# A change to a kernel

A Trainium2 kernel in Tile. Each change is traced through the code before it is run; then its result is given, and at the end why.

## The inputs

From the reference program:

~~~python
kernel_name = 'mk_prb_d2_jaxref_r4_18b752'
~~~

The reference program's inputs, by name, type and shape:

~~~text
L0_attn_x: float32 [8, 512, 256]
L0_attn_W_DKV: float32 [256, 64]
L0_attn_W_UK: float32 [64, 256]
L0_attn_W_UV: float32 [64, 256]
L0_attn_W_UQ: float32 [256, 256]
L0_attn_W_O: float32 [256, 256]
L0_ffn_w1_w: float32 [1024, 256]
L0_ffn_w1_s: float32 [1024]
L0_ffn_w2_w: float32 [1024, 256]
L0_ffn_w2_s: float32 [1024]
L0_ffn_h1_w: float32 [1024, 1024]
L0_ffn_h1_s: float32 [1024]
L0_ffn_h2_w: float32 [1024, 1024]
L0_ffn_h2_s: float32 [1024]
L0_ffn_w3_w: float32 [256, 1024]
L0_ffn_w3_s: float32 [256]
L1_attn_Wqkv: float32 [768, 256]
L1_attn_Wout: float32 [256, 256]
L1_attn_Wpos: float32 [16, 4]
L1_attn_coeffs: float32 [4, 101]
L1_ffn_controller: float32 [256, 16, 4]
L1_ffn_f1: float32 [256, 16, 4, 64]
L1_ffn_f2: float32 [16, 4, 64, 256]
L1_ffn_bias: float32 [16, 4, 64]
~~~

## The kernel

This version passes the check below. Parts that the changes do not touch are left out, as marked.

~~~python
from collections import deque
from contextlib import ExitStack
import numpy as np
import concourse.bass as bass
import concourse.tile as tile
from concourse import mybir
from concourse._compat import with_exitstack
from concourse.masks import make_identity
F32 = mybir.dt.float32
F32R = mybir.dt.float32r
I32 = mybir.dt.int32
BF16 = mybir.dt.bfloat16
# ... lines 13 to 15 left out
PSUM = bass.MemoryType.PSUM
DRAM = bass.MemoryType.DRAM
P = 128
B, S, D = 8, 512, 256
NT = B * S // P
TPB = S // P
H, HD = 16, 16
LAT = 64
HID = 1024
NO = HID // P
NTAP, NFILT, RES = 101, 4, 128
ES, ESZ, NE = 64, 64, 16
SKEW = 896
BIG = 1e30
EPS = 1e-5
C_GM = 0
C_TIE = 8
C_REV = 24
C_CAUSAL = 152
C_ALL = 664
def shape_constants():
    p = np.arange(P)
    c = np.zeros((P, C_ALL), np.float32)
    c[:, C_GM : C_GM + 8] = (p // NE)[:, None] == np.arange(8)[None, :]
    c[:, C_TIE : C_TIE + NE] = np.float32(1e-6) * (np.arange(NE, dtype=np.float32) * np.float32(1.0 / (NE - 1)))
    c[:, C_REV : C_REV + P] = np.eye(P)[::-1]
    c[:, C_CAUSAL : C_CAUSAL + S] = np.where(np.arange(S)[None, :] - 384 > p[:, None], BIG, 0.0)
    proto = np.arange(RES, dtype=np.float32) * np.float32(1.0 / (RES - 1))
    dist = np.abs(np.arange(2 * S - 1) - (S - 1)).astype(np.float32) / np.float32(S - 1)
    idx = np.clip(np.round(dist * np.float32(RES - 1)).astype(np.int32), 0, RES - 1)
    at = idx[None, :] - np.arange(NTAP)[:, None]
    ramp = np.zeros((NTAP, 2 * S), np.float32)
    ramp[:, : 2 * S - 1] = np.where(at >= 0, proto[np.maximum(at, 0)], 0.0)
    return c, ramp
@with_exitstack
def block_kernel(ctx: ExitStack, tc: tile.TileContext, a: dict, out: bass.AP):
    nc = tc.nc
    cpool = ctx.enter_context(tc.tile_pool(name="const", bufs=1))
    dram = ctx.enter_context(tc.tile_pool(name="dram", bufs=1, space=DRAM))
    turn = [0]
    def evacuate(dst, src):
        turn[0] ^= 1
        if turn[0]:
            nc.vector.tensor_copy(dst, src)
# ... lines 60 to 68 stand in the diff
    x2d = dram.tile([B * S, D], F32, name="x2d")
    xnd = dram.tile([B * P, 2 * S], F32, name="xnd")
    cst = cpool.tile([P, C_ALL], F32, name="cst")
    nc.scalar.dma_start(cst, a["cst"])
    ident = cpool.tile([P, P], F32, name="ident")
    make_identity(nc, ident)
    def load_k(pool, name, width, eng, k=D):
        t = pool.tile([P, k // P, width], F32, name=name)
        eng.dma_start(t, a[name].rearrange("(k p) n -> p k n", p=P))
# ... lines 78 to 83 stand in the diff
    def norm_steps(layer, b, pool):
        for t in range(TPB):
# ... lines 86 to 108 stand in the diff
            pass
    def transpose_steps(srcs, dst, psum, tag, evacuate):
        for i in range(0, len(srcs), 2):
            ps = psum.tile([P, 2, 2, P], F32, tag=tag, name="xT_ps")
            for j in range(2):
                for d in range(2):
                    nc.tensor.transpose(ps[:, d, j, :], srcs[i + j][:, d * P : (d + 1) * P], ident)
            yield
            evacuate(
                dst[:, :, i * P : (i + 2) * P],
                ps.rearrange("p d j q -> p d (j q)"),
            )
# ... lines 121 to 133 stand in the diff
        mybir.EngineType.Activation,
# ... lines 135 to 148 stand in the diff
            self.work = pool("aw", 2)
            self.pts = pool("pts", 3)
            self.prp = pool("prep", 2)
            self.cnp = pool("cn", cn_bufs)
            self.stacks = []
            for i in range(stacks):
                qs = self.fixed.tile([P, 4, S], F32R, name=f"qs{i}")
                ks = self.fixed.tile([P, 4, S], F32R, name=f"ks{i}")
                self.stacks.append((qs, ks))
            self.vst = []
            for i in range(2 if causal else 1):
                self.vst.append(self.fixed.tile([P, 4, TPB, 4, 2 * HD], F32, name=f"vst{i}"))
            self.qd = {b: dram.tile([2 * D, S], F32, name=f"qd{int(causal)}{b}") for b in range(B)}
            self.kd = {b: dram.tile([2 * D, S], F32, name=f"kd{int(causal)}{b}") for b in range(B)}
            self.vd = {b: dram.tile([P, 4 * S], F32, name=f"vd{int(causal)}{b}") for b in range(B)}
# ... lines 164 to 169 stand in the diff
            nc.gpsimd.memset(ks[64:, :, :].bitcast(F32), 0.0)
# ... lines 171 to 178 stand in the diff
        def leave_v(self, b):
            nc.sync.dma_start(self.vd[b], self.vst[b % len(self.vst)].rearrange("p g j r e -> p (g j r e)"))
        def load(self, t):
            if t >= len(self.order):
                return
            b, g = self.order[t]
            if 0 < t < len(self.stacks):
                self.clear(t)
            qs, ks = self.stacks[t % len(self.stacks)]
            rows = slice(g * 8 * HD, (g + 1) * 8 * HD)
            q = self.qd[b][rows, :].rearrange("(r p) t -> p r t", p=2 * HD)
            k = self.kd[b][rows, :].rearrange("(r p) t -> p r t", p=2 * HD)
            for i in range(2):
                nc.sync.dma_start(qs[32 * i : 32 * i + 32].bitcast(F32), q)
            nc.sync.dma_start(ks[0:32].bitcast(F32), k)
            nc.sync.dma_start(ks[32:48].bitcast(F32), k[16:32])
            nc.sync.dma_start(ks[48:64].bitcast(F32), k[0:16])
            v = self.work.tile([P, TPB, 4, 2 * HD], F32, tag="v", name="v", bufs=len(self.stacks) + 1)
            nc.sync.dma_start(v.rearrange("p j r e -> p (j r e)"), self.vd[b][:, g * S : (g + 1) * S])
            least = self.work.tile([P, TPB, 4], F32, tag="least", name="least", bufs=3)
            self.jobs[t] = {"qs": qs, "ks": ks, "v": v, "least": least, "p": {}}
        def first(self, s, r):
            t, c = divmod(s, 4)
# ... lines 202 to 213 stand in the diff
                rhs=job["ks"][:ROW_M, r, :n],
                start=True,
                stop=True,
            )
            if self.causal:
                add = cst[:, C_CAUSAL + 384 - c * P : C_CAUSAL + S]
            else:
                add = self.bias_of(self.order[t][1], r, c)
            junk = self.work.tile([P, S], F32, tag="junk", name="junk")
            nc.vector.tensor_tensor_reduce(
                junk[:, :width], ps[:, :width], add, 1.0, 3e38, ALU.add, ALU.min, job["least"][:, c, r : r + 1]
            )
        def maxima(self, t):
            job = self.jobs[t]
            parts = self.work.tile([P, TPB, 2, 4], F32R, tag="parts", name="parts")
# ... lines 229 to 241 stand in the diff
                    job["qs"][ROW_M + part : ROW_M + part + 1].bitcast(F32), rows[4 * part : 4 * part + 4, :].bitcast(F32)
                )
            yield
        def second(self, n, r):
            t, j = divmod(n, 4)
            job = self.jobs[t]
            lo = j * P if self.causal else 0
            base = min(lo, 256)
            if r == 0:
                job["p"][j] = self.pts.tile([P, 4, S], F32, tag="pt", name="pt")
            pt = job["p"][j]
            pair = base == 256
            if not pair or r % 2 == 0:
                job["t"] = self.ps_t.tile([P, S], F32, tag="t", name="t_ps")
            ps = job["t"]
            at = 256 * (1 - r % 2) if pair else 0
            nc.tensor.matmul(
                ps[:, base - at : S - at],
                lhsT=job["ks"][:, r, j * P : (j + 1) * P],
                rhs=job["qs"][:, r, base:],
# ... lines 262 to 264 left out
            if not self.causal:
                nc.vector.tensor_tensor(pt[:, r, :], ps, self.bias_of(self.order[t][1], r, j), ALU.add)
                nc.scalar.activation(pt[:, r, :], pt[:, r, :], AF.Exp, scale=-1.0)
            elif not pair:
                nc.scalar.activation(pt[:, r, lo:], ps[:, lo:], AF.Exp, scale=-1.0)
            elif r % 2:
                nc.scalar.activation(
                    pt[:, r - 1 : r + 1, lo:],
                    ps.rearrange("p (r q) -> p r q", r=2)[:, :, lo - 256 :],
# ... lines 274 to 276 left out
            if self.causal and r == 3:
                nc.gpsimd.affine_select(
                    out=pt[:, :, lo : lo + P],
                    in_=pt[:, :, lo : lo + P],
# ... lines 281 to 286 left out
        def weigh(self, n):
            t, j = divmod(n, 4)
            job = self.jobs[t]
            lo = j * P if self.causal else 0
            if j == 0:
                job["ctx"] = self.ps_c.tile([P, S], F32, tag="c", name="ctx_ps")
            for r in range(4):
                nc.tensor.matmul(
                    job["ctx"][32 * r : 32 * r + 32, lo:],
                    lhsT=job["v"][:, j, r, :],
                    rhs=job["p"][j][:, r, lo:],
# ... lines 298 to 311 stand in the diff
            yield True
            by_head = tp.rearrange("p c (r e) -> p c r e", e=2 * HD)
            inv = self.work.tile([P, TPB, 4], F32, tag="inv", name="inv")
            nc.vector.reciprocal(inv, by_head[:, :, :, HD])
            if b not in self.cn:
                self.cn[b] = self.cnp.tile([P, TPB, D], F32, tag="cn", name="cn")
            nc.vector.tensor_tensor(
                self.cn[b][:, :, g * 4 * HD : (g + 1) * 4 * HD].rearrange("p c (r e) -> p c r e", e=HD),
                by_head[:, :, :, :HD],
                inv.unsqueeze(3).to_broadcast([P, TPB, 4, HD]),
                ALU.mult,
            )
# ... lines 324 to 329 stand in the diff
                ps = self.ps_m.tile([P, S], F32, tag="m", name="ct_ps")
                for c in range(TPB):
                    nc.tensor.transpose(ps[:, c * P : (c + 1) * P], cn[:, c, d * P : (d + 1) * P], ident)
# ... lines 333 to 338 stand in the diff
                    for d in range(2):
                        nc.tensor.matmul(
                            ps[:, i, :],
                            lhsT=cnT[:, d, (c + i) * P : (c + i + 1) * P],
                            rhs=self.w_out[:, d, :],
                            start=(d == 0),
                            stop=(d == 1),
                        )
                yield True
                nc.vector.tensor_add(x[b][:, c : c + 2, :], x[b][:, c : c + 2, :], ps)
                yield
            self.done(b)
        def run(self, extra):
            jobs = len(self.order)
            behind, urgent, held = deque(), deque(), [None]
            def advance(queue, n=1):
                for _ in range(n):
                    while queue:
                        try:
                            next(queue[0])
                            break
                        except StopIteration:
                            queue.popleft()
            def close():
                while held[0] or urgent or behind:
                    queue = held[0] or urgent or behind
                    try:
                        held[0] = queue if next(queue[0]) else None
                        return
# ... lines 368 to 385 stand in the diff
                        self.first(s, r)
                    if 0 <= n < 4 * jobs:
                        self.second(n, r)
# ... lines 389 to 409 stand in the diff
        scales = {}
        for name in ("s1", "s2", "sh1", "sh2"):
            scales[name] = wpool.tile([P, NO], F32, name=name)
            nc.gpsimd.dma_start(scales[name], a[name])
        s3 = wpool.tile([P, D], F32, name="s3")
        nc.gpsimd.dma_start(s3, a["s3"].partition_broadcast(P))
        ffw = (("w1T", D, HID), ("w2T", D, HID), ("h1T", HID, HID), ("h2T", HID, HID), ("w3T", HID, D))
        copied = {n: dram.tile([k, w], F32, name=f"{n}_c") for n, k, w in ffw}
        somed = dram.tile([P, 1], I32, name="somed")
        flag = wpool.tile([1, 1], I32, name="flag")
        def look_at_weights(pool):
            bits = pool.tile([P, HID], I32, name="bits")
# ... lines 422 to 434 stand in the diff
            some = pool.tile([P, 1], I32, name="some")
            nc.vector.tensor_single_scalar(bits, bits, 4095, ALU.bitwise_and)
            nc.vector.tensor_reduce(some, bits, AX.X, ALU.max)
            nc.sync.dma_start(somed, some)
            row = pool.tile([1, P], I32, name="row")
            nc.sync.dma_start(row, somed.rearrange("p o -> o p"))
            yield
            nc.vector.tensor_reduce(flag, row, AX.X, ALU.max)
            yield
        with ExitStack() as st:
            qkvw = st.enter_context(tc.tile_pool(name="qkvw", bufs=1))
            wdkv = load_k(qkvw, "wdkv", LAT, nc.scalar)
            wuq = load_k(qkvw, "wuq", D, nc.scalar)
            wuk = qkvw.tile([LAT, D], F32, name="wuk")
            nc.scalar.dma_start(wuk, a["wuk"])
# ... lines 450 to 456 stand in the diff
            nc.gpsimd.dma_start(coef, a["coeffs"])
            wpos = sp.tile([NFILT, H], F32, name="wpos")
            nc.gpsimd.dma_start(wpos, a["wposT"])
            def bias_by_distance():
                t_ps = att.ps_m.tile([NTAP, H], F32, tag="m", name="t_ps")
                nc.tensor.matmul(t_ps, lhsT=coef, rhs=wpos, start=True, stop=True)
                yield
                taps = sp.tile([NTAP, H], F32, name="taps")
                nc.vector.tensor_scalar_mul(taps, t_ps, -1.0)
                yield
                for i in range(2):
                    half = slice(i * S, (i + 1) * S)
                    ramp = sp.tile([NTAP, S], F32, tag="ramp", name="ramp")
                    nc.gpsimd.dma_start(ramp, a["ramp"][:, half])
                    vb_ps = att.ps_m.tile([H, S], F32, tag="m", name="vb_ps")
                    nc.tensor.matmul(vb_ps, lhsT=taps, rhs=ramp, start=True, stop=True)
                    yield
                    vb = sp.tile([H, S], F32, tag="vb", name="vb")
                    evacuate(vb, vb_ps)
                    nc.gpsimd.dma_start(vbias[:, half], vb)
# ... lines 477 to 494 stand in the diff
                ckv = pool.tile([LAT, S], F32, tag="ckv", name="ckv")
                yield
                evacuate(ckv, c_ps)
                yield
                yield from project(
                    pool, psum, "m", lambda k, m: wuq[:, k, m * P : (m + 1) * P], lambda k: xnT[:, k, :], 2, 2,
                    lambda m, ps: split(pool, ps, -(HD**-0.5), att.qd[b][2 * m * P : 2 * (m + 1) * P, :]),
                )
                yield from project(
                    pool, psum, "m", lambda k, m: wuk[:, m * P : (m + 1) * P], lambda k: ckv, 1, 2,
                    lambda m, ps: split(pool, ps, 1.0, att.kd[b][2 * m * P : 2 * (m + 1) * P, :]),
                )
                for t in range(0, TPB, 2):
                    v_ps = psum.tile([P, 2, D], F32, tag="m", name="v_ps")
                    for j in range(2):
                        nc.tensor.matmul(
                            v_ps[:, j, :], lhsT=ckv[:, (t + j) * P : (t + j + 1) * P], rhs=wuv, start=True, stop=True
                        )
                    yield
                    att.keep_v(b, t, v_ps)
                    yield
# ... lines 516 to 537 stand in the diff
                wp = st.enter_context(tc.tile_pool(name="ffm", bufs=1))
                xin = st.enter_context(tc.tile_pool(name="ffx", bufs=2))
                hid = st.enter_context(tc.tile_pool(name="hid", bufs=2))
                tmp = st.enter_context(tc.tile_pool(name="fft", bufs=2))
                ps_f = st.enter_context(tc.tile_pool(name="ps_f", bufs=6, space=PSUM))
                ps_o = st.enter_context(tc.tile_pool(name="ps_o", bufs=2, space=PSUM))
                xT = {}
                def fetch(b):
                    xT[b] = xin.tile([P, 2, S], F32, tag="xT", name="xT")
                    nc.sync.dma_start(xT[b].rearrange("p k n -> p (k n)"), xnd[b * P : (b + 1) * P, :])
                    fetch_x(xin, b, x1d)
                fetch(0)
                ws = {}
                for n, k, w in ffw:
                    ws[n] = wp.tile([P, k // P, w], WT, name=f"{n}_m")
                    src = (copied[n] if fast else a[n]).rearrange("(k p) n -> p k n", p=P)
                    dst = ws[n].bitcast(F32) if fast else ws[n]
                    for q in range(0, k // P, 2):
                        nc.sync.dma_start(dst[:, q : q + 2, :], src[:, q : q + 2, :])
                def parts(t, k, value):
# ... lines 558 to 560 left out
                    nc.vector.tensor_tensor(t[1][:, k, :], value, t[0][:, k, :].bitcast(F32), ALU.subtract)
# ... lines 562 to 565 left out
                def product(ps, pairs):
                    for i, (l, r) in enumerate(pairs):
                        nc.tensor.matmul(ps, lhsT=l, rhs=r, start=(i == 0), stop=(i == len(pairs) - 1))
                for b in range(B):
# ... lines 570 to 575 left out
                    if b + 1 < B:
# ... lines 577 to 580 left out
                    for o in range(NO):
                        cols = slice(o * P, (o + 1) * P)
                        gate = ps_f.tile([P, S], F32, tag="f", name="gate")
                        product(gate, [(ws["w1T"][:, k, cols], p[:, k, :]) for k in range(2) for p in xs])
                        val = ps_f.tile([P, S], F32, tag="f", name="val")
                        product(val, [(ws["w2T"][:, k, cols], p[:, k, :]) for k in range(2) for p in xs])
# ... lines 587 to 589 left out
                        nc.vector.scalar_tensor_tensor(hf, val, scales["s2"][:, o : o + 1], sg, ALU.mult, ALU.mult)
                        parts(ha, o, hf)
                    for w, sc in (("h1T", "sh1"), ("h2T", "sh2")):
                        hb = hidden(NO)
                        for o in range(NO):
                            cols = slice(o * P, (o + 1) * P)
                            ps = ps_f.tile([P, S], F32, tag="f", name="hid_ps")
                            product(ps, [(ws[w][:, k, cols], p[:, k, :]) for k in range(NO) for p in ha])
# ... lines 598 to 601 left out
                    for t in range(TPB):
                        rows = slice(t * P, (t + 1) * P)
                        ps = ps_o.tile([P, D], F32, tag="o", name="ffo")
                        product(ps, [(p[:, k, rows], ws["w3T"][:, k, :]) for k in range(NO) for p in ha])
                        y = tmp.tile([P, D], F32, tag="y", name="y")
                        nc.vector.tensor_mul(y, s3, ps)
                        nc.vector.tensor_add(x[b][:, t, :], x[b][:, t, :], y)
                    norm_stats(1, b, tmp)
                    leave_x(b, x2d)
        differ = nc.values_load(flag[0:1, 0:1], min_val=0, max_val=4095)
        with tc.If(differ == 0) as arm:
            feed_forward(True)
        with arm.Else():
            feed_forward(False)
    x3d = dram.tile([B * S, D], F32, name="x3d")
# ... lines 617 to 661 stand in the diff
                    psum,
                    "m",
                    lambda k, m: wqkv[:, k, kind * D + m * P : kind * D + (m + 1) * P],
                    lambda k: xt[:, k, :],
                    2,
                    2,
                    lambda m, ps: split(pool, ps, scale, dst[b][2 * m * P : 2 * (m + 1) * P, :]),
                )
            for t in range(0, TPB, 2):
                v_ps = psum.tile([P, 2, D], F32, tag="m", name="v_ps")
                for j in range(2):
                    for k in range(2):
                        nc.tensor.matmul(
                            v_ps[:, j, :],
                            lhsT=xt[:, k, (t + j) * P : (t + j + 1) * P],
                            rhs=wqkv[:, k, 2 * D : 3 * D],
                            start=(k == 0),
# ... lines 679 to 707 stand in the diff
    NG = 64
    TT = 8
    NQ = 4
    QS = ES // NQ
    with ExitStack() as st:
        fpool = st.enter_context(tc.tile_pool(name="experts", bufs=1))
        xpool = st.enter_context(tc.tile_pool(name="x", bufs=B))
        work = st.enter_context(tc.tile_pool(name="mw", bufs=2))
        one = st.enter_context(tc.tile_pool(name="mw1", bufs=1))
        ps_a = st.enter_context(tc.tile_pool(name="ps_a", bufs=2, space=PSUM))
        ps_b = st.enter_context(tc.tile_pool(name="ps_b", bufs=6, space=PSUM))
# ... lines 719 to 722 left out
        for qd in range(NQ):
# ... lines 724 to 727 left out
            f1.append(t1)
            t2 = fpool.tile([P, QS // 2, D], F32, tag=f"f2_{qd}", name=f"f2_{qd}")
# ... lines 730 to 732 left out
            f2.append(t2)
        def tok(ch, tt):
            return ch * 2 + tt // TPB, tt % TPB
        def route(ch):
            perm_ps = ps_a.tile([P, TT, ES], F32, tag="a", name="perm_ps")
            for i in range(2):
                xt = one.tile([P, 2, S], F32, tag="xt", name="xt")
                transpose_tiles([xn1[2 * ch + i][:, t, :] for t in range(TPB)], xt, ps_a, "a")
# ... lines 741 to 745 left out
                lg = work.tile([ES, S // NE, NE], F32, tag="lg", name="lg")
                nc.vector.tensor_tensor(
                    lg,
                    l_ps.rearrange("p (g t) -> p g t", t=NE),
                    cst[:ES, C_TIE : C_TIE + NE].unsqueeze(1).to_broadcast([ES, S // NE, NE]),
                    ALU.add,
                )
                top = work.tile([ES, S // NE], F32, tag="top", name="top")
                nc.vector.tensor_reduce(top, lg, AX.X, ALU.max)
                won = work.tile([ES, S // NE, NE], F32, tag="won", name="won")
# ... lines 756 to 759 left out
                for t in range(TPB):
                    nc.tensor.transpose(
                        perm_ps[:, i * TPB + t, :], wf[:, t * P : (t + 1) * P], ident[:ES, :ES]
                    )
            perm = work.tile([P, TT, ES], F32, tag="perm", name="perm")
            evacuate(perm, perm_ps)
            return perm
        def gather(ch, qd, perm):
            sel = work.tile([P, 2, QS, NG], F32, tag="sel", name="sel")
            permT = work.tile([P, TT, P], F32, tag="permT", name="permT")
            for t0 in range(0, TT, 4):
                pt_ps = ps_a.tile([P, 4, P], F32, tag="a", name="pmT_ps")
                for t1 in range(t0, t0 + 4, 2):
                    g_ps = ps_b.tile([P, 2, 2, P], F32, tag="b", name="g_ps")
                    for j in range(2):
                        tt = t1 + j
                        b, t = tok(ch, tt)
                        bd = work.tile([P, 8, QS], F32, tag="bd", name="bd", bufs=4)
                        nc.gpsimd.tensor_tensor(
                            bd,
                            perm[:, tt, qd * QS : (qd + 1) * QS].unsqueeze(1).to_broadcast([P, 8, QS]),
                            cst[:, C_GM : C_GM + 8].unsqueeze(2).to_broadcast([P, 8, QS]),
                            ALU.mult,
# ... lines 783 to 799 left out
        def up(qd, sel):
# ... lines 801 to 811 left out
            inner = work.tile([P, QS // 2, NG], F32, tag="inner", name="inner")
            for r in range(QS // 2):
                nc.scalar.activation(
# ... lines 815 to 817 left out
                    bias=fbias[:, qd * (QS // 2) + r : qd * (QS // 2) + r + 1],
                )
            return inner
        def combine(ch, qd, inner, permT):
            down = work.tile([P, 2, NG, QS], F32, tag="down", name="down")
            for d in range(2):
                d_ps = [ps_b.tile([P, QS // 2, NG], F32, tag="b", name="d_ps") for _ in range(2)]
# ... lines 825 to 838 left out
            for t1 in range(0, TT, 2):
                i_ps = ps_b.tile([P, 2, D], F32, tag="b", name="i_ps")
# ... lines 841 to 847 left out
                rows = work.tile([P, 2, D], F32, tag="rows", name="rows")
                evacuate(rows, i_ps)
                y_ps = ps_b.tile([P, 2, D], F32, tag="b", name="y_ps")
                for j in range(2):
                    nc.tensor.matmul(y_ps[:, j, :], lhsT=permT[:, t1 + j, :], rhs=rows[:, j, :], start=True, stop=True)
# ... lines 853 to 861 left out
        for b in range(B):
            xn1[b] = fpool.tile([P, TPB, D], F32, tag=f"xn{b}", name=f"xn1_{b}")
            nc.sync.dma_start(xn1[b], xn1d[b * S : (b + 1) * S, :].rearrange("(t p) d -> p t d", p=P))
            fetch_x(xpool, b, x3d)
        perms = {0: route(0)}
        sel, permT = gather(0, 0, perms[0])
        for i, (ch, qd) in enumerate(units):
# ... lines 869 to 876 left out
def kernel(**inputs):
    import concourse.bacc as _bacc
    from concourse.bass_utils import run_bass_kernel_spmd as _run
    i = {k: np.asarray(v) for k, v in inputs.items()}
    def columns(v):
        return v.reshape(-1, P).T
    cst, ramp = shape_constants()
    laid = {
        "x": i["L0_attn_x"].reshape(B * S, D),
# ... lines 886 to 889 left out
        "wo": i["L0_attn_W_O"],
# ... lines 891 to 904 left out
        "ctrl": i["L1_ffn_controller"].reshape(D, ES),
        "f1": i["L1_ffn_f1"].reshape(D, ES * ESZ),
        "f2": i["L1_ffn_f2"].reshape(ES * ESZ, D),
        "fbias": columns(i["L1_ffn_bias"].reshape(-1)),
        "cst": cst,
# ... lines 910 to 913 left out
    for name, v in laid.items():
        v = np.ascontiguousarray(v)
        arrays[f"in_{name}"] = v
        args[name] = nc.dram_tensor(f"in_{name}", v.shape, mybir.dt.from_np(v.dtype), kind="ExternalInput").ap()
    out = nc.dram_tensor("out_0", (B * S, D), F32, kind="ExternalOutput").ap()
# ... lines 919 to 921 left out
    return r.results[0]["out_0"].reshape(B, S, D)
~~~

## The check

Each version is built for the chip and then run in the instruction-level simulator with its race detector on. The run must end, and the outputs must be finite and agree with the reference within bounds. A version can fail by a data race, a semaphore race, a deadlock, NaN or inf, wrong values, a read of memory that it has not written, or a refusal by the build. The simulator fills memory that was never written with NaN and refuses most reads of bytes that still belong to an earlier tile. Tile gives a tile its slot at its first write; tiles of one tag take their slots in the order in which the code first writes them, while other ready work may be reordered; a deadlock over slots is found when the kernel is built.

## Change 1, to the kernel above

~~~diff
--- before.py
+++ after.py
@@ -60,9 +60,9 @@
         else:
             nc.scalar.copy(dst, src)
     x = {}
-    def fetch_x(pool, b, src):
-        x[b] = pool.tile([P, TPB, D], F32, tag="x", name="x")
-        nc.sync.dma_start(x[b], src[b * S : (b + 1) * S, :].rearrange("(t p) d -> p t d", p=P))
+    def fetch_x(pool, b, src, tag="x", to=x):
+        to[b] = pool.tile([P, TPB, D], F32, tag=tag, name="x")
+        nc.sync.dma_start(to[b], src[b * S : (b + 1) * S, :].rearrange("(t p) d -> p t d", p=P))
     def leave_x(b, dst):
         nc.sync.dma_start(dst[b * S : (b + 1) * S, :].rearrange("(t p) d -> p t d", p=P), x[b])
     x1d = dram.tile([B * S, D], F32, name="x1d")
@@ -78,6 +78,8 @@
         return t
     mv = cpool.tile([P, 2, NT, 2], F32, name="mv")
     rstd = cpool.tile([P, 2, NT], F32, name="rstd")
+    power = cpool.tile([P, TPB], F32, name="power")
+    nc.gpsimd.memset(power, -0.5)
     def norm_stats(layer, b, pool):
         for _ in norm_steps(layer, b, pool):
             pass
@@ -86,23 +88,23 @@
             st = pool.tile([P, 6], F32, tag="bn", name="bn")
             nc.vector.bn_stats(st, x[b][:, t, :])
             nc.vector.bn_aggr(mv[:, layer, b * TPB + t, :], st)
+            if t % 2:
+                yield
         ve = pool.tile([P, TPB], F32, tag="ve", name="ve")
         nc.vector.tensor_scalar_add(ve, mv[:, layer, b * TPB : (b + 1) * TPB, 1], EPS)
-        sd = pool.tile([P, TPB], F32, tag="sd", name="sd")
-        yield
-        nc.scalar.activation(sd, ve, AF.Sqrt)
         yield
         r0 = pool.tile([P, TPB], F32, tag="r0", name="r0")
-        nc.vector.reciprocal(r0, sd)
+        nc.gpsimd.tensor_tensor(r0, ve, power, ALU.pow)
+        yield
         r2 = pool.tile([P, TPB], F32, tag="r2", name="r2")
         nc.vector.tensor_mul(r2, r0, r0)
         nc.vector.tensor_mul(r2, r2, ve)
         nc.vector.tensor_scalar(r2, r2, -0.5, 1.5, ALU.mult, ALU.add)
         nc.vector.tensor_mul(rstd[:, layer, b * TPB : (b + 1) * TPB], r0, r2)
-    def normalise(layer, b, t, dst):
+    def normalise(layer, b, t, dst, src=None):
         i = b * TPB + t
         nc.vector.tensor_scalar(
-            dst, x[b][:, t, :], mv[:, layer, i, 0:1], rstd[:, layer, i : i + 1], ALU.subtract, ALU.mult
+            dst, (x[b] if src is None else src)[:, t, :], mv[:, layer, i, 0:1], rstd[:, layer, i : i + 1], ALU.subtract, ALU.mult
         )
     def transpose_tiles(srcs, dst, psum, tag):
         for _ in transpose_steps(srcs, dst, psum, tag, evacuate):
@@ -121,13 +123,14 @@
             yield
     ROW_M = 96
     def split(pool, ps, scale, dst):
+        rows = dst.rearrange("(h l i) t -> l h i t", l=2, i=HD)
         hi = pool.tile([P, S], F32R, tag="hi", name="hi")
         nc.scalar.activation(hi, ps, AF.Copy, scale=scale)
+        nc.sync.dma_start(rows[0], hi.bitcast(F32))
+        yield
         lo = pool.tile([P, S], F32R, tag="lo", name="lo")
         nc.vector.scalar_tensor_tensor(lo, ps, scale, hi.bitcast(F32), ALU.mult, ALU.subtract)
-        rows = dst.rearrange("(h l i) t -> l h i t", l=2, i=HD)
-        for part, t in enumerate((hi, lo)):
-            nc.sync.dma_start(rows[part], t.bitcast(F32))
+        nc.sync.dma_start(rows[1], lo.bitcast(F32))
     ORDERED = {
         mybir.EngineType.PE,
         mybir.EngineType.DVE,
@@ -135,14 +138,18 @@
         mybir.EngineType.Pool,
         mybir.EngineType.SP,
     }
+    def pause():
+        for _ in range(2):
+            yield
     class Attention:
         def __init__(self, st, causal, order, lag, stacks, bias_of, w_out, fetch, done, cn_bufs):
+            self.eager = not causal
             self.late = 3 if causal else 1
             self.causal, self.order, self.lag, self.bias_of = causal, order, lag, bias_of
             self.w_out, self.fetch, self.done = w_out, fetch, done
             pool = lambda name, bufs, **k: st.enter_context(tc.tile_pool(name=name, bufs=bufs, **k))
-            self.ps_s = pool("ps_s", 2, space=PSUM)
-            self.ps_t = pool("ps_t", 3, space=PSUM)
+            self.ps_s = pool("ps_s", 3 if causal else 2, space=PSUM)
+            self.ps_t = pool("ps_t", 2 if causal else 3, space=PSUM)
             self.ps_c = pool("ps_c", 1, space=PSUM)
             self.ps_m = pool("ps_m", 2, space=PSUM)
             self.fixed = pool("stacks", 1)
@@ -164,6 +171,7 @@
             self.jobs = {}
             self.cn = {}
             self.tasks = deque()
+            self.spare = deque()
         def clear(self, i):
             qs, ks = self.stacks[i]
             nc.gpsimd.memset(qs[64:, :, :].bitcast(F32), 0.0)
@@ -171,8 +179,8 @@
             nc.gpsimd.memset(ks[ROW_M : ROW_M + 2, :, :].bitcast(F32), -1.0)
             if i < len(self.vst):
                 nc.gpsimd.memset(self.vst[i], 1.0)
-        def keep_v(self, b, t, v_ps):
-            nc.vector.tensor_copy(
+        def keep_v(self, b, t, v_ps, copy=nc.vector.tensor_copy):
+            copy(
                 self.vst[b % len(self.vst)][:, :, t : t + 2, :, :HD].rearrange("p g j r e -> p j g r e"),
                 v_ps.rearrange("p j (g r e) -> p j g r e", g=4, e=HD),
             )
@@ -202,12 +210,7 @@
             job = self.jobs[t]
             width = (c + 1) * P if self.causal else S
             n = max(width, 256)
-            if n == 256:
-                if r % 2 == 0:
-                    job["s"] = self.ps_s.tile([P, S], F32, tag="s", name="s_ps")
-                ps = job["s"][:, r % 2 * n : r % 2 * n + n]
-            else:
-                ps = self.ps_s.tile([P, S], F32, tag="s", name="s_ps")
+            ps = self.ps_s.tile([P, S], F32, tag="s", name="s_ps")
             nc.tensor.matmul(
                 ps[:, :n],
                 lhsT=job["qs"][:ROW_M, r, c * P : (c + 1) * P],
@@ -229,13 +232,14 @@
             nc.vector.tensor_copy(parts[:, :, 0, :], job["least"])
             nc.vector.tensor_tensor(parts[:, :, 1, :], job["least"], parts[:, :, 0, :].bitcast(F32), ALU.subtract)
             yield
+            yield from pause()
             ps = self.ps_m.tile([8, S], F32, tag="m", name="m_ps")
             for c in range(TPB):
                 nc.tensor.transpose(
                     ps[:, c * P : (c + 1) * P], parts[:, c].rearrange("p l r -> p (l r)").bitcast(F32), ident
                 )
             yield True
-            rows = self.work.tile([8, S], F32R, tag="rows", name="rows")
+            rows = self.work.tile([8, S], F32R, tag="rows", name="rows", bufs=1)
             nc.scalar.copy(rows, ps)
             for part in range(2):
                 nc.sync.dma_start(
@@ -298,14 +302,15 @@
                     start=(j == 0),
                     stop=(j == 3),
                 )
-        def finish(self, t):
+        def take(self, t):
+            cx = self.work.tile([P, S], F32, tag="cx", name="cx")
+            nc.scalar.copy(cx, self.jobs.pop(t)["ctx"])
+            return self.finish(t, cx)
+        def finish(self, t, cx):
             b, g = self.order[t]
             if g == 3 and self.fetch is not None:
                 self.fetch(b)
-            cx = self.work.tile([P, S], F32, tag="cx", name="cx")
-            nc.scalar.copy(cx, self.jobs[t]["ctx"])
-            del self.jobs[t]
-            yield
+            yield from pause()
             tp = self.ps_m.tile([P, TPB, P], F32, tag="m", name="tp_ps")
             for c in range(TPB):
                 nc.tensor.transpose(tp[:, c, :], cx[:, c * P : (c + 1) * P], ident)
@@ -324,6 +329,7 @@
             yield
             if g < 3:
                 return
+            yield from pause()
             cn = self.cn.pop(b)
             cnT = self.work.tile([P, 2, S], F32, tag="cnT", name="cnT", bufs=1)
             for d in range(2):
@@ -333,6 +339,7 @@
                 yield True
                 nc.scalar.copy(cnT[:, d, :], ps)
                 yield
+            yield from pause()
             for c in range(0, TPB, 2):
                 ps = self.ps_m.tile([P, 2, D], F32, tag="m", name="o_ps")
                 for i in range(2):
@@ -368,18 +375,20 @@
                     except StopIteration:
                         queue.popleft()
                         held[0] = None
+            extra(-1)
+            advance(self.tasks, 6)
             self.clear(0)
-            for task in extra(-1):
-                for _ in task:
-                    pass
+            while self.tasks:
+                advance(self.tasks)
             self.load(0)
             for n in range(-self.lag, 4 * jobs + 1):
                 s = n + self.lag
                 if s < 4 * jobs and s % 4 == 0:
-                    while self.tasks:
-                        advance(self.tasks)
-                    self.tasks.extend(extra(s // 4))
-                if s < 4 * jobs and s % 4 == 2:
+                    extra(s // 4)
+                if s < 4 * jobs and s % 4 == (0 if self.causal else 2):
+                    if s // 4 % 4 == 3:
+                        while self.tasks:
+                            advance(self.tasks)
                     self.load(s // 4 + 1)
                 for r in range(4):
                     if s < 4 * jobs:
@@ -389,21 +398,27 @@
                     if r == self.late and 0 <= n - 1 < 4 * jobs:
                         self.weigh(n - 1)
                         if n % 4 == 0:
-                            behind.append(self.finish(n // 4 - 1))
+                            behind.append(self.take(n // 4 - 1))
                     close()
-                    advance(self.tasks)
+                    if self.eager:
+                        advance(self.spare)
+                        advance(self.tasks)
+                    else:
+                        advance(self.tasks or self.spare)
                 if s < 4 * jobs and s % 4 == 3:
                     urgent.append(self.maxima(s // 4))
             while behind or urgent:
                 close()
+            while self.spare:
+                advance(self.spare)
     def project(pool, psum, tag, lhs_of, rhs_of, nk, n_chunks, keep):
         for m in range(n_chunks):
             ps = psum.tile([P, S], F32, tag=tag, name="proj_ps")
             for k in range(nk):
                 nc.tensor.matmul(ps, lhsT=lhs_of(k, m), rhs=rhs_of(k), start=(k == 0), stop=(k == nk - 1))
-            yield None
-            keep(m, ps)
-            yield None
+            yield
+            yield from keep(m, ps)
+            yield
     vbias = dram.tile([H, 2 * S], F32, name="vbias")
     with ExitStack() as layer0:
         wpool = layer0.enter_context(tc.tile_pool(name="ffw", bufs=1))
@@ -422,13 +437,14 @@
             nc.vector.memset(bits, 0)
             behind = None
             for n, k, w in ffw:
-                nc.sync.dma_start(copied[n], a[n])
                 rows = HID // w
                 for r in range(0, k // P, rows):
                     st = pool.tile([P, rows, w], F32, tag="st", name="st", bufs=2)
-                    nc.sync.dma_start(st, a[n][r * P : (r + rows) * P, :].rearrange("(k p) n -> p k n", p=P))
+                    at = slice(r * P, (r + rows) * P)
                     if behind is not None:
                         nc.vector.tensor_tensor(bits, bits, behind, ALU.bitwise_or)
+                    nc.sync.dma_start(st, a[n][at, :].rearrange("(k p) n -> p k n", p=P))
+                    nc.sync.dma_start(copied[n][at, :], a[n][at, :])
                     behind = st.rearrange("p k n -> p (k n)").bitcast(I32)
                     yield
             nc.vector.tensor_tensor(bits, bits, behind, ALU.bitwise_or)
@@ -450,7 +466,7 @@
             wuv = qkvw.tile([LAT, D], F32, name="wuv")
             nc.scalar.dma_start(wuv, a["wuv"])
             wo = load_k(qkvw, "wo", D, nc.scalar)
-            xpool = st.enter_context(tc.tile_pool(name="x0", bufs=3))
+            xpool = st.enter_context(tc.tile_pool(name="x0", bufs=4))
             sp = st.enter_context(tc.tile_pool(name="setup", bufs=1))
             looks = look_at_weights(sp)
             coef = sp.tile([NFILT, NTAP], F32, name="coef")
@@ -477,18 +493,18 @@
                     yield
             def prep0(b):
                 pool, psum = att.prp, att.ps_m
-                fetch_x(xpool, b, a["x"])
-                yield
                 yield from norm_steps(0, b, pool)
                 xn = [pool.tile([P, D], F32, tag="xn", name="xn", bufs=4) for _ in range(TPB)]
                 for t in range(TPB):
                     normalise(0, b, t, xn[t])
                     if t % 2:
                         yield
+                yield from pause()
                 xnT = pool.tile([P, 2, S], F32, tag="xnT", name="xnT")
                 for i in range(0, TPB, 2):
                     yield from transpose_steps(xn[i : i + 2], xnT[:, :, i * P : (i + 2) * P], psum, "m", evacuate)
                 nc.sync.dma_start(xnd[b * P : (b + 1) * P, :], xnT.rearrange("p k n -> p (k n)"))
+                yield from pause()
                 c_ps = psum.tile([LAT, S], F32, tag="m", name="c_ps")
                 for k in range(2):
                     nc.tensor.matmul(c_ps, lhsT=wdkv[:, k, :], rhs=xnT[:, k, :], start=(k == 0), stop=(k == 1))
@@ -516,22 +532,24 @@
                 att.leave_v(b)
             def extra0(t):
                 if t < 0:
-                    return [prep0(0)]
-                more = []
+                    fetch_x(xpool, 0, a["x"])
+                    fetch_x(xpool, 1, a["x"])
+                    att.tasks.append(prep0(0))
+                    return
                 if t % 4 == 0 and t // 4 + 1 < B:
-                    more.append(prep0(t // 4 + 1))
-                if t == 2:
-                    more.append(bias_by_distance())
+                    att.tasks.append(prep0(t // 4 + 1))
+                if t % 4 == 3 and t // 4 + 2 < B:
+                    fetch_x(xpool, t // 4 + 2, a["x"])
+                if t == 3:
+                    att.spare.append(bias_by_distance())
                 if t % 4:
-                    more.append(next(looks, None) for _ in range(1 + (t > 16)))
-                return more
+                    next(looks, None)
             att = Attention(
-                st, True, [(b, g) for b in range(B) for g in range(4)], 8, 4, None, wo, None, lambda b: leave_x(b, x1d), 2
+                st, True, [(b, g) for b in range(B) for g in range(4)], 7, 4, None, wo, None, lambda b: leave_x(b, x1d), 2
             )
             with tc.manual_schedule(engines=ORDERED):
                 att.run(extra0)
-                for _ in looks:
-                    raise RuntimeError("weights left unseen")
+                assert next(looks, None) is None
         def feed_forward(fast):
             WT = F32R if fast else F32
             with ExitStack() as st:
@@ -617,45 +635,48 @@
     xn1d = dram.tile([B * S, D], F32, name="xn1d")
     with ExitStack() as st:
         lpool = st.enter_context(tc.tile_pool(name="l1", bufs=1))
-        xpool = st.enter_context(tc.tile_pool(name="x1", bufs=2))
-        bpool = st.enter_context(tc.tile_pool(name="bias", bufs=2))
-        skp = st.enter_context(tc.tile_pool(name="skew", bufs=1))
+        xpool = st.enter_context(tc.tile_pool(name="x1", bufs=1))
+        bpool = st.enter_context(tc.tile_pool(name="bias", bufs=1))
         wqkv = load_k(lpool, "wqkvT", 3 * D, nc.scalar)
         wout = load_k(lpool, "woutT", D, nc.scalar)
         bias = {}
-        def build_bias(g):
-            bias[g] = []
-            for r in range(4):
-                h = 4 * g + r
-                sk = skp.tile([P, SKEW], F32, tag="sk", name="sk")
-                row = vbias[h : h + 1, 0:1]
-                nc.sync.dma_start(sk, bass.AP(row.tensor, row.offset, [[1, P], [1, SKEW]]))
-                t = bpool.tile([P, SKEW], F32, tag=f"bias{r}", name=f"bias{r}")
-                bias[g].append(t)
-                for i in range(2):
-                    cols = slice(i * (SKEW // 2), (i + 1) * (SKEW // 2))
-                    ps = att1.ps_m.tile([P, SKEW // 2], F32, tag="m", name="b_ps")
-                    nc.tensor.matmul(ps, lhsT=cst[:, C_REV : C_REV + P], rhs=sk[:, cols], start=True, stop=True)
-                    yield
-                    nc.scalar.copy(t[:, cols], ps)
-                    yield
+        def build_bias(heads):
+            w = SKEW // 2
+            halves = [(h, i) for h in heads for i in range(2)]
+            skewed = deque()
+            def read(h, i):
+                sk = bpool.tile([P, w], F32, tag="sk", name="sk", bufs=3)
+                row = vbias[h : h + 1, i * w : i * w + 1]
+                nc.sync.dma_start(sk, bass.AP(row.tensor, row.offset, [[1, P], [1, w]]))
+                skewed.append(sk)
+            for at in halves[:2]:
+                read(*at)
+            yield
+            for n, (h, i) in enumerate(halves):
+                if n + 2 < len(halves):
+                    read(*halves[n + 2])
+                if i == 0:
+                    bias[h] = bpool.tile([P, SKEW], F32, name=f"bias{h}")
+                ps = att1.ps_m.tile([P, w], F32, tag="m", name="b_ps")
+                nc.tensor.matmul(ps, lhsT=cst[:, C_REV : C_REV + P], rhs=skewed.popleft(), start=True, stop=True)
+                nc.scalar.copy(bias[h][:, i * w : (i + 1) * w], ps)
+                yield
         def prep1(b):
             pool, psum = att1.prp, att1.ps_m
-            fetch_x(xpool, b, x2d)
-            yield
-            yield
             xn = pool.tile([P, TPB, D], F32, tag="xn", name="xn", bufs=1)
             for t in range(TPB):
-                normalise(1, b, t, xn[:, t, :])
+                normalise(1, b, t, xn[:, t, :], x_in.pop(b) if t == TPB - 1 else x_in[b])
                 if t % 2:
                     yield
             nc.sync.dma_start(xn1d[b * S : (b + 1) * S, :].rearrange("(t p) d -> p t d", p=P), xn)
             yield
+            yield from pause()
             xt = pool.tile([P, 2, S], F32, tag="xt", name="xt", bufs=1)
             for i in range(0, TPB, 2):
                 yield from transpose_steps(
                     [xn[:, i + j, :] for j in range(2)], xt[:, :, i * P : (i + 2) * P], psum, "m", nc.scalar.copy
                 )
+            yield from pause()
             for kind, dst, scale in ((0, att1.qd, -(HD**-0.5)), (1, att1.kd, 1.0)):
                 yield from project(
                     pool,
@@ -679,29 +700,35 @@
                             stop=(k == 1),
                         )
                 yield
-                att1.keep_v(b, t, v_ps)
+                att1.keep_v(b, t, v_ps, nc.scalar.copy)
                 yield
             att1.leave_v(b)
+        x_in = {}
         def extra1(t):
             if t < 0:
-                return [prep1(0), build_bias(0), prep1(1)]
-            more = []
-            if t + 2 < B:
-                more.append(prep1(t + 2))
-            if t % B == 2 and t // B < 3:
-                more.append(build_bias(t // B + 1))
-            return more
+                fetch_x(xpool, 0, x2d, "in", x_in)
+                att1.tasks.append(build_bias(range(4)))
+                att1.tasks.append(prep1(0))
+                return
+            if t == 0:
+                fetch_x(xpool, 1, x2d, "in", x_in)
+            if t < 3:
+                att1.spare.append(build_bias(range(4 * t + 4, 4 * t + 8)))
+            if t % 4 == 0 and t // 4 + 1 < B:
+                att1.tasks.append(prep1(t // 4 + 1))
+            if t % 4 == 3 and t // 4 + 2 < B:
+                fetch_x(xpool, t // 4 + 2, x2d, "in", x_in)
         att1 = Attention(
             st,
             False,
-            [(b, g) for g in range(4) for b in range(B)],
+            [(b, g) for b in range(B) for g in range(4)],
             6,
             3,
-            lambda g, r, c: bias[g][r][:, (TPB - 1 - c) * P : (TPB - 1 - c) * P + S],
+            lambda g, r, c: bias[4 * g + r][:, (TPB - 1 - c) * P : (TPB - 1 - c) * P + S],
             wout,
             lambda b: fetch_x(xpool, b, x2d),
             lambda b: leave_x(b, x3d),
-            B,
+            2,
         )
         with tc.manual_schedule(engines=ORDERED):
             att1.run(extra1)
~~~

### Trace

**Step 1. The hunks.**
- `fetch_x` gains `tag` and `to`.
- `power` [P,4] is added to the constants.
- `norm_steps` replaces Sqrt and reciprocal by a Pool `pow` and yields more often; `normalise` gains `src`.
- `split` becomes a generator, with hi and lo in separate steps.
- `pause` is two empty yields.
- PSUM for causal becomes s 3, t 2, c 1, m 2.
- `spare` is a second task queue; `keep_v` gains `copy`.
- `first` takes one bank per call.
- `maxima` pauses, and `rows` has one buffer. `take` copies ctx early; `finish` pauses.
- `run` has new drain and load points.
- `look_at_weights` copies to DRAM by rows.
- Pool x0 goes from 3 to 4, and layer 0 lag from 8 to 7.
- Layer 1 gets 16 bias tiles, half-width `sk`, tags "x" and "in", b-major order, and cn 2.

**Step 2. Norm.** Who writes `power` before `nc.gpsimd.tensor_tensor(r0, ve, power, ALU.pow)`? `nc.gpsimd.memset(power, -0.5)` at the top, whole tile. All operands are SBUF fp32 [128,4], so Pool touches no PSUM. (ve)^-0.5 is what 1/sqrt gave, and the Newton lines remain. The Trainium skill does not say whether Pool has `pow`; this stays a small doubt.

**Step 3. Task steps against `clear`.** `clear(0)` sets `vst[0]` to 1.0 and would erase an earlier `keep_v`. Before it, `advance(self.tasks, 6)` runs. In layer 0, six steps are four of norm and two of normalise. In layer 1, six of the nine bias steps run. No `keep_v` precedes it. `clear(1)` comes in `load(1)` at s=0, ahead of the first step of `prep0(1)`.

**Step 4. Stacks in layer 0, lag 7.** `load(t+1)` is at s=4t and reuses the stack of job t-3, whose last `second` is n=4t-9, s=4t-2. It is already emitted. `v` has 5 buffers; job t-4's last weigh is at s=4t-5. Layer 1: load at s=4t+2, job t-2's last `second` at s=4t+1, `v` 4. Both hold. `load(4)` reads `prep0(1)` output, and the drain at `s // 4 % 4 == 3` comes just before it.

**Step 5. Does `maxima` still finish in time?** It takes 5 closes. Appended after s=4t+3, it has 12 closes before n=4t in layer 0 and 8 in layer 1. A held behind-step costs at most one, so 6 fits. Its write of rows 96 and 97 is emitted before `second` reads.

**Step 6. `take` and `finish`.** cx has two slots. A finish costs 5 closes, or about 17 for g=3; takes are 16 closes apart and each maxima takes 5. After a g=3 finish the next one's transposes come about 25 closes late, under the 32 that two slots allow. ctx has one bank; the cx copy is emitted before the next job's first weigh.

**Step 7. x tiles.** Layer 0 has four slots. x[4] is fetched at t=11 (s=44) and needs `leave_x(0)`; job 3 is taken at n=16, s=23, and finishes near s=30. That precedes it on SP. In layer 1 "in" has one slot: x_in[1] is fetched at t=0 after `prep1(0)` was drained, x_in[2] at s=12 while `prep1(1)` normalised at s=0. Tag "x" is refetched in `finish`, after the preceding batch's `leave_x`, since behind is FIFO.

**Step 8. Looks.** Yields: 2+2+8+8+2 = 22, then the row and the flag, 24. Calls: t=1..31 with t%4 nonzero, 24. The flag is written on the last call, and the final `next` returns None. Every row of `copied` is covered; the OR of the older `st` is emitted before the third `st` DMA reuses its slot.

**Step 9. Bias.** The read spans offset i·448 + p + c, at most 448+127+447 = 1022, inside the 1024 columns of vbias, all written by `bias_by_distance`. That spare starts at s=12, needs about 7 of 16 advances, and so never stays suspended beside tasks. Heads 4–7 are built by s=2 and used at s=4; heads 8–11 by s=6, used at s=8; heads 12–15 by s=10, used at s=12. `sk` holds three live halves in three buffers.

**Step 10. Can three "m" tiles be live on two banks in layer 1?** Per r the order is close, spare, tasks. `maxima(0)` transposes at s=4 r=3 and is held until s=5 r=0. Spare does half 2 at that same r=3. Tasks: 2 normalise, 1 DMA, 2 pauses, 4 transpose steps, 2 pauses, then three steps per projection from step 12. Step 19 (s=4 r=2) is hi of the k projection m=0; lo is step 20, after the spare's matmul. So three tiles overlap.

The bias matmul waits for a bank. The k tile's last reader is lo on VectorE, whose hi stands earlier on ScalarE than the bias copy. No VectorE instruction ahead of lo depends on that matmul, so lo runs and frees the bank. At s=8 r=3 the task index is 35, and `prep1(1)` ended at 28. No cycle forms; the margin is thin. Elsewhere at most two "m" tiles are live.

**Step 11. Space, layer 1, bytes.** Constants 3968; weights 8192; x and in 8192; bias 57344 + sk 5376; stacks 49152; vst 8192; aw 23104; pts 24576; prep 16384; cn 8192. The sum is 212672. The Trainium skill's SBUF page gives 224 KiB less 16 KiB, about 208 KiB. It fits with about 160 left. Layer 0: constants and ffw 5152, qkvw 6656, x0 16384, setup 17472, stacks and vst 81920, aw 25152, pts 24576, prep 24832, cn 8192, giving 210336. PSUM is 8 banks in each.

**Step 12. Operands.** `keep_v(b, t, v_ps, nc.scalar.copy)` gives ScalarE a destination of four free dims (j, g, r, e; strides 128, 512, 32, 1), none mergeable. VectorE took this pattern before. The SBUF page describes an operand as a 4-D layout of step and count pairs, which four free dims fill; whether ACTIVATE carries the fourth is not stated. ScalarE may read PSUM and write SBUF. `first` uses at most one bank.

**Step 13. Weighing.** No race, stale slot or cycle followed from the printed lines. The riskiest access is the third "m" tile at s=4 r=3, closed by the lo `scalar_tensor_tensor` on VectorE. What remains is a build refusal, over the four-dim ScalarE copy, Pool `pow` or the narrow SBUF margin. The forecast is a pass.

Verdict before the run: it passes the check (chance of passing: 71 in 100).

### Result

The version passed the check. It also gave the right result on a Trainium2 chip.

## Why change 1 passed

A near version deadlocked:

~~~text
DeadlockException: Deadlock detected!
Tile ctx_ps_1537 (needed by I-1538, InstMatmult from kernel.py::295) is waiting for a slot of tag 'c' of pool 'ps_c' (bufs=1); all of that tag's slots are held by ctx_ps_1361.
If the tiles on a line above must be live at the same time, raise bufs= for their tag or give some of them another tag.
  line 922, in kernel: with tile.TileContext(nc) as tc:
~~~

From that version to this one (the hunks that bear on the fault; 8 others are left out):

~~~diff
--- before.py
+++ after.py
@@ -300,12 +303,12 @@
                     stop=(j == 3),
                 )
-        def finish(self, t):
+        def take(self, t):
+            cx = self.work.tile([P, S], F32, tag="cx", name="cx")
+            nc.scalar.copy(cx, self.jobs.pop(t)["ctx"])
+            return self.finish(t, cx)
+        def finish(self, t, cx):
             b, g = self.order[t]
             if g == 3 and self.fetch is not None:
                 self.fetch(b)
-            cx = self.work.tile([P, S], F32, tag="cx", name="cx")
-            nc.scalar.copy(cx, self.jobs[t]["ctx"])
-            del self.jobs[t]
-            yield
             yield from pause()
             tp = self.ps_m.tile([P, TPB, P], F32, tag="m", name="tp_ps")
@@ -395,7 +399,11 @@
                         self.weigh(n - 1)
                         if n % 4 == 0:
-                            behind.append(self.finish(n // 4 - 1))
+                            behind.append(self.take(n // 4 - 1))
                     close()
-                    advance(self.tasks or self.spare)
+                    if self.eager:
+                        advance(self.spare)
+                        advance(self.tasks)
+                    else:
+                        advance(self.tasks or self.spare)
                 if s < 4 * jobs and s % 4 == 3:
                     urgent.append(self.maxima(s // 4))
~~~

`ps_c` has one buffer, so the copy out of one job's `ctx` must be issued before the next job's `weigh` first writes it, or at least ahead of any ScalarE work that needs TensorE results from behind that write. `take` does this by running `nc.scalar.copy(cx, self.jobs.pop(t)["ctx"])` when the job is appended to `behind`, four `close` calls before that write.

The near version made the same copy the first step of the generator `finish`, behind every earlier finish. With the added pauses, a g=3 finish had 17 yields and each `maxima` 5. In layer 0, counting from the g=3 finish's first close as 0, the next job is appended at close 16 and the following `weigh` comes before close 20, but the copy would come at close 27. ScalarE then holds, ahead of the copy, work that needs later TensorE results. This matches `ctx_ps_1537` waiting while `ctx_ps_1361` holds tag 'c'. Which jobs these are is not printed; likely they are the two after a g=3 job.

The kernel before change 1 also copied in `finish`, but had 11 yields for g=3 and 3 for `maxima`, which fits inside 16. The rule, one slot freed by its last reader, comes from the message and the code. The near version gave no program for a chip.

The trace in hindsight. Step 6 decided it: "the cx copy is emitted before the next job's first weigh". It gave this one sentence, and step 13 ranked the third "m" tile first instead.

False counts:
- Step 6, "A finish costs 5 closes, or about 17 for g=3": the yields are 4 and 16, since `close` goes on after StopIteration.
- Step 6, "about 25 closes late": in layer 0 the next transposes come at close 28 from the g=3 take, 12 after their own take at 16.
- Step 10, "the task index is 35": by the count that gives 19 at s=4 r=2, it is 36.

The pass and the chip result settle Pool `pow`, the four-dim ScalarE copy and the narrow SBUF margin. No verdict step rested on left-out lines.

To carry over. When pauses lengthen a queued generator that holds the copy out of a single-buffer PSUM tile, count the queue steps between the append and the next first write; check that the copy is issued within them.
